# A change to a kernel

A Trainium2 kernel in raw Bass for eight cores. Each change is traced through the code before it is run; then its result is given, and at the end why.

## The inputs

From the reference program:

~~~python
kernel_name = 'mk_vit_tower_d1_tok_img768_r4_cf57db'
~~~

The reference program's inputs, by name, type and shape, before any split over the cores:

~~~text
x: float32 [32, 96, 96, 3]
L0_tok_W: float32 [768, 192]
L0_tok_b: float32 [192]
L0_tok_emb_table: float32 [38, 192]
L0_attn_w_qkv: float32 [576, 192]
L0_attn_w_proj: float32 [192, 192]
L0_attn_b_proj: float32 [192]
L0_ffn_ln1_g: float32 [192]
L0_ffn_ln1_b: float32 [192]
L0_ffn_in_proj_w: float32 [576, 192]
L0_ffn_in_proj_b: float32 [576]
L0_ffn_out_proj_w: float32 [192, 192]
L0_ffn_out_proj_b: float32 [192]
L0_ffn_ln2_g: float32 [192]
L0_ffn_ln2_b: float32 [192]
L0_ffn_router_w: float32 [8, 192]
L0_ffn_router_b: float32 [8]
L0_ffn_w1: float32 [8, 192, 768]
L0_ffn_b1: float32 [8, 768]
L0_ffn_w2: float32 [8, 768, 192]
L0_ffn_b2: float32 [8, 192]
~~~

## The kernel

This version passes the check below. Parts that the changes do not touch are left out, as marked.

~~~python
from contextlib import ExitStack
import numpy as np
import concourse.bass as bass
from concourse import mybir
F32 = mybir.dt.float32
ALU = mybir.AluOpType
ACT = mybir.ActivationFunctionType
AX = mybir.AxisListType
CORES, IMAGES, GRID, PATCH, D = 8, 32, 6, 16, 192
OWN = IMAGES // CORES
OTHERS = IMAGES - OWN
NPATCH = GRID * GRID
TOK = NPATCH + 1
S = TOK + 1
PADS = 64 - TOK
PD = PATCH * PATCH * 3
PC = PD // 128
PIECES = 3
KB = D // 2
OT = 2
PER = OWN // OT
OR = PER * S
XT = 8
XR = OTHERS * NPATCH // XT
TILES = OT + XT
TILE_ROWS = [OR] * OT + [XR] * XT
OWN_COLS = OWN * S
TR = PER * TOK
MC = OWN * TOK
COLS = OWN_COLS + OTHERS * NPATCH
H, DH = 12, 16
HU = 3
NU = H // HU
NG = NU // 2
R = HU * S
UW = 64
UNITS = IMAGES * NU
ITERS = 6
NP = H // 2
HG = H // 4
HP = 128
ALPHA = float(min(np.roots([1.0, 7.0, 15.0, 13.0]).real))
BETA = 7.0 + ALPHA
SHIFT = 13.0 / ALPHA / BETA
STEP = 0.25 * ALPHA * BETA
GROUPS = 4
E, DFF = 8, 768
FC = DFF // 128
EU = E * FC
RING = 12
H_BANKS = 6
FIRST_BLOCK = 8
BLOCKS = [range(0, FIRST_BLOCK)] + [range(j, min(j + H_BANKS, EU)) for j in range(FIRST_BLOCK, EU, H_BANKS)]
KC = D // 64
OUT_ROWS = [slice(0, 32), slice(32, TOK)]
def hidden_bank(j):
    return j % 4 if j < FIRST_BLOCK else (j - FIRST_BLOCK) % H_BANKS
SPREAD = 3
WARM_UP = 7
PE_LEAD = 109
FILL = {(0, 3): 3, (1, 3): 2, (0, 9): 7, (1, 9): 2, (0, 10): 2, (1, 12): 3}
GELU_FILL = 6
LATE = [(0, 11), (1, 11), (1, 12)]
EPS = 1e-5
SCALE = DH ** -0.5
ROOT = float(np.float32(np.sqrt(PADS)))
BIG = 3.0e38
CHUNK_TILES = 2
CHUNK_IMAGES = CHUNK_TILES * XR // NPATCH
CHUNKS = [(0, OWN, 0, OT)] + [(OWN + i * CHUNK_IMAGES, CHUNK_IMAGES, OT + i * CHUNK_TILES, CHUNK_TILES)
                              for i in range(XT // CHUNK_TILES)]
HALVES = 2
KEY_IMAGES = OWN + 2 * CHUNK_IMAGES
def key_image(img):
    return img if img < OWN else OWN + (img - OWN) % (2 * CHUNK_IMAGES)
HALF_ROWS = [slice(0, 64), slice(64, 128)]
BATCHES = [(0, OWN, g, 0) for g in range(NG)]
for chunk in range(1, len(CHUNKS)):
    first = CHUNKS[chunk][0]
    for i, n in ((0, OWN), (OWN, CHUNK_IMAGES - OWN)):
        BATCHES += [(first + i, n, g, chunk) for g in range(NG)]
def last_batch(chunk):
    return max(b for b, batch in enumerate(BATCHES) if batch[3] == chunk)
BATCH_UNITS = [n * HALVES for _, n, _, _ in BATCHES]
UNIT0 = [sum(BATCH_UNITS[:b]) for b in range(len(BATCHES))]
OWN_UNITS = OWN * NU
PAIRS = len(BATCHES) // NG
SUM_ROWS = 64 + HU * PAIRS
SUM_COLS = max(BATCH_UNITS) * S
C_ID = 0
C_SHIFT = C_ID + 128
C_W = C_SHIFT + S
C_HEAD = C_W + 1
C_ONE = C_HEAD + HU
C_HALF = C_ONE + 128
C_STACK = C_HALF + 1
C_SEL = C_STACK + 64
C_COLS = C_SEL + 64 + HU * (PAIRS - 1)
def build(nc, pat_own, pat_oth, w_tok, pos, b_tok, consts, wqk1, wv1, wproj1, bproj1, wqk2, bq2, bk2, wv2, bv2,
          wproj2, bproj2, affine, affine2, router, b_router, w1, w2, b1, b2, pick, out):
    with ExitStack() as ctx:
        embedding = ExitStack()
        scoring = ExitStack()
        def sb(name, shape, stack=ctx):
            return stack.enter_context(nc.sbuf_tensor(f"{name}_sb", shape, F32))
        def sem(name):
            return ctx.enter_context(nc.semaphore(name))
        def sems(name, n):
            return [sem(f"{name}{i}") for i in range(n)]
# ... lines 110 to 116 left out
        X = [sb(f"x_{s}", [128, NP, S]) for s in range(OWN)]
        V = [sb(f"v_{s}", [128, NP, S]) for s in range(OWN)]
        W = [sb(f"w_{s}", [128, NP, S]) for s in range(OWN)]
        gall = [sb(f"gall_{s}", [128, NP, S]) for s in range(OWN)]
        at = sb("at", [64 + S, OWN, H, S])
        ht = sb("ht", [128, RING, MC])
# ... lines 123 to 206 left out
        vs = sb("vs", [64 + S, OT, D])
        ubd = sb("ubd", [128, OWN, NP, 2 * DH])
        red = sb("red", [R, 2])
        diag, fin = sb("diag", [R, 2, R]), sb("fin", [128, 3])
        cinv = sb("cinv", [128, 1])
        idle = sb("idle", [128, 256])
        warm = sb("warm", [1, 1])
        ps = ctx.enter_context(nc.psum_tensor("ps", [128, 8, 512], F32))
# ... lines 215 to 217 left out
        u_bank = [sc_bank[0], sc_bank[1], qk_bank[0], cs_bank]
        inv_bank = [bank[0], bank[1], bank[4], qk_bank[1]]
        spread_max = bank[4][:, 256:512]
        chain_bank = [bank[0:4], bank[4:8]]
        def at2_bank(t, s):
            return chain_bank[t][(0, 3)[s % PER]]
        pair_bank = [ps[:, 2:4, :], ps[:, 6:8, :]]
        spread_bank = [bank[2], bank[5], bank[6]]
        h_bank, y_bank, out_bank = [bank[i] for i in (0, 1, 3, 4, 2, 5)], bank[7], [bank[4], bank[0]]
        tok_in, consts_in, pos_in = sems("tok_in", PIECES), sem("consts_in"), sems("pos_in", 2)
        patches_in = sems("patches_in", OT + XT)
        qk1_in, attn1_in, attn2_in, moe_in, w1_in, w2_in = (sem("qk1_in"), sem("attn1_in"), sem("attn2_in"), sem("moe_in"),
                                                           sem("w1_in"), sem("w2_in"))
        out_done = sem("out_done")
        idle_ready = sem("idle_ready")
        pos_ready, zeroed, zeroed2, cls_done = sems("pos_ready", 2), sem("zeroed"), sem("zeroed2"), sem("cls_done")
        dve_step = sem("dve_step")
        var2_done, veps2_done, rstd2_done = sems("var2_done", OT), sems("veps2_done", OT), sems("rstd2_done", OT)
        vepsu_done, rstdu_done = sems("vepsu_done", OT), sems("rstdu_done", OT)
        var_done, veps_done, rstd_done = sem("var_done"), sem("veps_done"), sem("rstd_done")
        emb_ps, h_done, xn_done, xt_ps, xt_sb = sem("emb_ps"), sem("h_done"), sem("xn_done"), sem("xt_ps"), sem("xt_sb")
        qk_ps, qk_sb = sem("qk_ps"), sem("qk_sb")
        sc_ps, sub_done, exp_done, rz_done, en_done, cs_ps = (sem("sc_ps"), sem("sub_done"), sem("exp_done"), sem("rz_done"),
                                                              sem("en_done"), sem("cs_ps"))
        an_done, at_ps, at_sb, gram_ps, gram_sb = sem("an_done"), sem("at_ps"), sem("at_sb"), sem("gram_ps"), sem("gram_sb")
        v_ps, v_sb, u_ps, u_sb = sem("v_ps"), sem("v_sb"), sem("u_ps"), sem("u_sb")
        diag_done, spread_ps, cinv_done = sem("diag_done"), sem("spread_ps"), sem("cinv_done")
        x_done, x_seen, half_ps, r_done, vw_done = (sems("x_done", OWN), sems("x_seen", OWN), sems("half_ps", OWN),
                                                    sems("r_done", OWN), sems("vw_done", OWN))
        zeroed3 = sem("zeroed3")
        bias_ps, bias_sb = sem("bias_ps"), sem("bias_sb")
        nt_ps, nt_sb, proj_ps = sem("nt_ps"), sem("nt_sb"), sem("proj_ps")
        hown_b, h2_done, u_done, ub_done, xn2_done = sem("hown_b"), sem("h2_done"), sem("u_done"), sem("ub_done"), sem("xn2_done")
        x2_ps, x2_sb, qk2_ps, qk2_sb0, qk2_sb1 = sem("x2_ps"), sem("x2_sb"), sem("qk2_ps"), sem("qk2_sb0"), sem("qk2_sb1")
        v2_ps, v2_sb = sems("v2_ps", OT), sem("v2_sb")
        sc2_ps, sub2_done, exp2_done, an2_done = sem("sc2_ps"), sem("sub2_done"), sem("exp2_done"), sem("an2_done")
        at2_ps, at2_sb, ot_ps, ot_sb, mix_ps = (sem("at2_ps"), sems("at2_sb", PER), sem("ot_ps"),
                                                          sem("ot_sb"), sem("mix_ps"))
        xp_done, xm_n, xm_ps, xm_sb, router_ps, lsh_done, pe8_done = (sem("xp_done"), sem("xm_n"), sem("xm_ps"), sem("xm_sb"),
                                                                      sem("router_ps"), sem("lsh_done"), sem("pe8_done"))
        cmb_done, cmbt_ps, cmbt_sb, cb_ps, cb_sb0, cb_sb1 = (sem("cmb_done"), sem("cmbt_ps"), sem("cmbt_sb"), sem("cb_ps"),
                                                             sem("cb_sb0"), sem("cb_sb1"))
        h_ps, gelu_done, hc_done, down_done, yt_sb, yo_ps, outs_done = (
            sem("h_ps"), sem("gelu_done"), sem("hc_done"), sem("down_done"), sems("yt_sb", OT), sem("yo_ps"),
            sem("outs_done"))
        hacc_done = sem("hacc_done")
        cmbt_zero, warm_done, v2_end, yt_zero = sem("cmbt_zero"), sem("warm_done"), sem("v2_end"), sem("yt_zero")
        block = ctx.enter_context(nc.Block())
        GROUP_PIECES = HALVES + HU
        QK_PIECES = NG * GROUP_PIECES
        class Steps:
            def __init__(self, eng, sem_):
                self.eng, self.sem, self.n = eng, sem_, 0
            def done(self, ins):
                self.n += 1
                ins.then_inc(self.sem, 1)
            def wait(self):
                self.eng.wait_ge(self.sem, self.n)
        def tokens(ap):
            return ap.rearrange("p (s n) -> p s n", n=S)[:, :, 0:TOK]
        def token_cols(t):
            return slice(t * TR, (t + 1) * TR)
        def cols(i):
            return slice(i * OR, (i + 1) * OR) if i < OT else slice(OWN_COLS + (i - OT) * XR, OWN_COLS + (i - OT + 1) * XR)
        def wide(ap, n):
            return ap.unsqueeze(2).to_broadcast([ap.shape[0], ap.shape[1], n])
        def pairs(b):
            return b[0:HP, 0:NP * S].rearrange("p (a n) -> p a n", n=S)
        def images_of(t):
            return range(t * PER, (t + 1) * PER)
        def unit_view(b, n, w=S):
            return b[0:R, 0:n * w].rearrange("p (a n) -> p a n", n=w)
        PE_ORDER = ("E0 E1 E2 T0 W4 E3 T1 Q0 T2 E4 T3 S0 Q1 E5 S1 T4 E6 S2 T5 M0 Q2 M1 E7 S3 T6 E8 S4 T7 M2 "
                    "Q3 M3 E9 S5 T8 S6 T9 M4 Q4 C0 B14 C1 C2 A0 B15 B16 B17 A1 M5 V0 V1 G0 G1 M6 G2 M7 M8 G3").split()
        DVE_ORDER = ("F0 F1 B0 F2 B1 F3 B2 B3 F4 S0 S1 B4 N0 N1 F5 S2 S3 B5 N2 N3 F6 S4 S5 B6 N4 N5 F7 S6 S7 B7 N6 N7 F8 S8 S9 "
                     "B8 N8 N9 F9 S10 S11 B9 N10 S12 S13 N11 A0 N12 N13 S14 S15 S16 S17 N14 N15 N16 N17").split()
        ACT_ORDER = ("T0 T1 Q0 T2 T3 X0 X1 Q1 T4 X2 X3 T5 X4 X5 Q2 T6 X6 X7 T7 X8 X9 Q3 T8 X10 X11 T9 X12 X13 Q4 X14 A0 "
                     "X15 A1 X16 X17 V0 G0 G1 G2 G3").split()
        POOL_ORDER = "R2 R3 R4 C0 N0 N1 R5 N2 N3 R6 N4 N5 R7 N6 N7 R8 N8 N9 R9 N10 N11 N12 N13 H0 H1 N14 N15 N16 N17".split()
        SEQUENCE = [("I", t, k) for k in range(2 * ITERS) for t in range(OT)]
        SEQUENCE += [("C", 0, 0), ("C", 0, 1), ("C", 1, 0), ("C", 1, 1)]
        for k in range(2, 11):
            SEQUENCE += [("C", 0, k), ("C", 1, k)]
        def spread_copy(copy, i):
            n = min(SPREAD, E - i * SPREAD)
            return copy(cb[:, i * SPREAD:i * SPREAD + n, :],
                        spread_bank[i][:, 0:n * MC].rearrange("p (e n) -> p e n", e=n))
        def out_features(copy, t):
            return copy(yt[:, :, t * OR:(t + 1) * OR].rearrange("p c (s n) -> p c s n", n=S)[:, :, :, 0:TOK],
                        y_bank[:, 0:KC * MC].rearrange("p (c s n) -> p c s n", c=KC, n=TOK)[:, :, t * PER:(t + 1) * PER, :])
        def run_sequence(inverse, chain):
            for kind, t, k in SEQUENCE:
                if kind == "I":
                    inverse(t, k)
                else:
                    chain(t, k)
        def run_experts(units, down, chain):
            for n, block_units in enumerate(BLOCKS):
                units(block_units)
                if n == 0:
                    for t, k in LATE:
                        chain(t, k)
                elif down:
                    down(BLOCKS[n - 1])
            if down:
                down(BLOCKS[-1])
        def run(order, steps):
            for step in order:
                steps[step[0]](int(step[1:]))
        @block.sync
        def _(sp):
# ... lines 329 to 357 left out
            for e in range(E):
                sp.dma_start(w1t[:, e, :, :, :], w1[e]).then_inc(w1_in, 16)
            sp.wait_ge(cs_ps, len(BATCHES))
            for e in range(E):
                if e == 0:
                    for s in range(OWN):
                        sp.wait_ge(half_ps[s], 2 * ITERS)
                elif e % 2 == 0:
                    sp.wait_ge((h2_done, x2_ps, sc2_ps)[e // 2 - 1], OT)
                sp.dma_start(w2t[:, e, :], w2[e]).then_inc(w2_in, 16)
            for t in range(OT):
                sp.wait_ge(outs_done, t + 1)
                for rows in OUT_ROWS:
                    sp.dma_start(out[t * PER, rows, :], outs[rows, t, :]).then_inc(out_done, 16)
            sp.wait_ge(out_done, 16 * OWN * len(OUT_ROWS))
        QK1_IN, ATTN1_IN, ATTN2_IN, MOE_IN = 16 * 2, 16 * 4, 16 * 10, 16 * 6
        @block.tensor
        def _(pe):
            mm = nc.tensor.matmul
            def tr(dst, src, n):
                return nc.tensor.transpose(dst, src, ident[0:n, 0:n])
            def keep_busy(free_bank, n):
                for _ in range(n):
                    mm(free_bank[:, 0:128], idle[:, 0:128], idle[:, 0:128], start=True, stop=True)
            def fill(free_bank, n):
                for _ in range(n):
                    mm(free_bank[:, 0:256], idle[:, 0:128], idle[:, 0:256], start=True, stop=True)
            def clear(b):
                mm(b[:, 0:NP * S], idle[:, 0:128], idle[:, 0:NP * S], start=True, stop=True)
            for _ in range(PE_LEAD):
                pe.nop(nofuse=True)
            pe.wait_ge(idle_ready, 1)
            for b in at_bank:
                fill(b[:, NP * S:], 1)
            def embed(i):
                if i > 0:
                    pe.wait_ge(patches_in[i], 16)
                if i >= 2:
                    pe.wait_ge(h_done, i - 1)
                m = TILE_ROWS[i]
                for k in range(PC):
                    if i == 0 and k % (PC // PIECES) == 0:
                        pe.wait_ge(tok_in[k // (PC // PIECES)], 32)
                    src = pt_own[:, i, k, :] if i < OT else pt_oth[:, i - OT, k, :]
                    last = mm(emb_bank[i % 2][0:m, 0:D], src, wtok[:, k, :], start=(k == 0), stop=(k == PC - 1))
                last.then_inc(emb_ps, 1)
            def turn(i):
                if i == 0:
                    pe.wait_ge(consts_in, 16)
                pe.wait_ge(xn_done, i + 1)
                if i >= 1:
                    pe.wait_ge(xt_sb, i)
                m = TILE_ROWS[i]
                tr(tr_bank[0:KB, 0:m], xn[0:m, i % 2, 0:KB], m)
                tr(tr_bank[0:KB, 128:128 + m], xn[0:m, i % 2, KB:D], m).then_inc(xt_ps, 1)
            def qk(chunk):
                first, n, t0, nt_ = CHUNKS[chunk]
                cs = slice(cols(t0).start, cols(t0 + nt_ - 1).stop)
                width = cs.stop - cs.start
                if chunk == 0:
                    pe.wait_ge(qk1_in, QK1_IN)
                pe.wait_ge(xt_sb, t0 + nt_)
                for g in range(NG):
                    if chunk >= 1:
                        pe.wait_ge(qk_sb, (chunk - 1) * QK_PIECES + (g + 1) * GROUP_PIECES)
                    for kind in range(2):
                        dst = qk_bank[g][:, kind * width:(kind + 1) * width]
                        mm(dst, wqk[0][0][:, 2 * g + kind, :], xt[:, 0, cs], start=True, stop=False)
                        last = mm(dst, wqk[0][1][:, 2 * g + kind, :], xt[:, 1, cs], start=False, stop=True)
                    last.then_inc(qk_ps, 1)
            def batch_scores(b):
                g = b % NG
                img, n, _, chunk = BATCHES[b]
                pe.wait_ge(qk_sb, QK_PIECES * chunk + GROUP_PIECES * (g + 1))
                if b == 2:
                    pe.wait_ge(cls_done, 2 * NG)
                if b >= 2:
                    pe.wait_ge(sub_done, b - 1)
                for i in range(n):
                    c = i * HALVES * S
                    last = mm(sc_bank[g][0:R, c:c + HALVES * S], qm[:, g, img + i, :, :].rearrange("p h n -> p (h n)"),
                              kt[:, g, key_image(img + i), :, :].rearrange("p k n -> p (k n)"), start=True, stop=True)
                last.then_inc(sc_ps, 1)
            def scores(pair):
                for g in range(NG):
                    batch_scores(NG * pair + g)
            def sums(pair):
                pe.wait_ge(en_done, NG * (pair + 1))
                for g, rows in enumerate(HALF_ROWS):
                    b = NG * pair + g
                    n = BATCH_UNITS[b]
                    mm(cs_bank[rows, 0:n * S], sel[pair], ex[:, UNIT0[b]:UNIT0[b] + n, :].rearrange("p u n -> p (u n)"),
                       start=(pair == 0), stop=(pair == PAIRS - 1)).then_inc(cs_ps, 1)
            def clear_inverse(s):
                if s == 0:
                    pe.wait_ge(h_done, TILES)
                if s == 2:
                    pe.wait_ge(xt_sb, TILES)
                if s == 3:
                    pe.wait_ge(qk_sb, QK_PIECES * len(CHUNKS))
                clear(inv_bank[s])
            def own_rows(s):
                return slice(s % PER * 64, s % PER * 64 + S)
            def own_at(pair):
                pe.wait_ge(an_done, 2)
                for t in range(NU):
                    for s in range(pair * PER, (pair + 1) * PER):
                        last = mm(at_bank[pair][own_rows(s), t * R:(t + 1) * R], an[:, s, t, :], ident[0:R, 0:R],
                                  start=True, stop=True)
                last.then_inc(at_ps, 1)
            def own_v(pair):
                if pair == 0:
                    pe.wait_ge(attn1_in, ATTN1_IN)
                    pe.wait_ge(qk_sb, QK_PIECES * (len(CHUNKS) - 1) + GROUP_PIECES)
                for k in range(2):
                    for s in range(pair * PER, (pair + 1) * PER):
                        last = mm(qk_bank[0][own_rows(s), pair * D:(pair + 1) * D], xt[:, k, s * S:(s + 1) * S], wv[0][k][:, :],
                                  start=(k == 0), stop=(k == 1))
                last.then_inc(v_ps, 1)
            def own_gram(s):
                pe.wait_ge(at_sb, 1 if s == 0 else OT)
                if s >= 2:
                    pe.wait_ge(gram_sb, s - 1)
                for h in range(H):
                    p, rows = h // 2, slice(h % 2 * 64, h % 2 * 64 + S)
                    last = mm(emb_bank[s % 2][rows, p * S:(p + 1) * S], at[own_rows(s), s // PER, h, :],
                              at[own_rows(s), s // PER, h, :], start=True, stop=True)
                last.then_inc(gram_ps, 1)
            def own_u(s):
                if s < 2:
                    pe.wait_ge(sub_done, len(BATCHES) - 1 + s)
                if s == 0:
                    pe.wait_ge(v_sb, 1)
                for h in range(H):
                    p, rows = h // 2, slice(h % 2 * 64, h % 2 * 64 + S)
                    last = mm(u_bank[s][rows, p * DH:(p + 1) * DH], at[own_rows(s), s // PER, h, :], vs[own_rows(s), s // PER, h * DH:(h + 1) * DH],
                              start=True, stop=True)
                last.then_inc(u_ps, 1)
            run(PE_ORDER, {"W": lambda n: fill(cs_bank, n), "E": embed, "T": turn, "Q": qk, "S": scores, "M": sums, "A": own_at, "G": own_gram, "V": own_v,
                           "C": clear_inverse, "B": batch_scores})
            pe.wait_ge(sub_done, len(BATCHES))
            fill(sc_bank[1], 1)
            pe.wait_ge(diag_done, 2)
            mm(spread_max[:, 0:2 * R], ones[0:R, :], diag[:, :, :].rearrange("p a n -> p (a n)"), start=True, stop=True)\
                .then_inc(spread_ps, 1)
            for s in range(PER):
                own_u(s)
            clear_inverse(OWN - 1)
            def taken(sem_, n):
                pe.wait_ge(sem_, n)
                pe.sem_inc(sem_, -n)
            def products(s, left, right, seen=None):
                for h in range(H):
                    p, half, rows = h // 2, HALF_ROWS[h % 2], slice(h % 2 * 64, h % 2 * 64 + S)
                    last = mm(inv_bank[s][rows, p * S:(p + 1) * S], left[half, p, :], right[half, p, :], start=True, stop=True)
                    if h == 0 and seen:
                        last.then_inc(seen, 1)
                last.then_inc(half_ps[s], 1)
            def square(s):
                taken(x_done[s], 1)
                products(s, X[s], X[s], x_seen[s])
            def multiply(s):
                taken(vw_done[s], 2)
                products(s, V[s], W[s])
            def project(src, l, t, dst):
                n = (NG, HG)[l]
                for g in range(n):
                    last = mm(dst, src[:, t, g, :], wproj[l][:, g, :], start=(g == 0), stop=(g == n - 1))
                return last
            def features(t, dst):
                tr(dst[0:KB, 0:OR], xn2[:, t, 0:KB], OR)
                return tr(dst[0:KB, OR:2 * OR], xn2[:, t, KB:D], OR)
            def values2(t, i):
                tok = slice((t * PER + i) * S, (t * PER + i + 1) * S)
                dst = chain_bank[t][1][0:S, i * D:(i + 1) * D]
                mm(dst, x2[0][:, tok], wv[1][0][:, :], start=True, stop=False)
                mm(dst, x2[1][:, tok], wv[1][1][:, :], start=False, stop=True).then_inc(v2_ps[t], 1)
            def chain(t, k):
                C = chain_bank[t]
                tok = slice(t * OR, (t + 1) * OR)
                images = range(t * PER, (t + 1) * PER)
                if k == 0:
# ... lines 540 to 542 left out
                    for s in images:
                        for p in range(NP):
                            g, j = p // 3, p % 3
                            c = g * OR + s % PER * S
                            last = mm(C[0][j * 32:(j + 1) * 32, c:c + S], ubd[0:64 + S, s, p, :], X[s][0:64 + S, p, :], start=True, stop=True)
                    last.then_inc(nt_ps, 1)
                    if t == 0:
# ... lines 550 to 554 left out
                if k == 1 and t == 1:
                    pe.wait_ge(attn2_in, ATTN2_IN)
                    for g in range(HG):
                        last = mm(C[2][0:OR, 0:D], bv[:, g, :], wproj[1][:, g, :], start=(g == 0), stop=(g == HG - 1))
                    last.then_inc(bias_ps, 1)
                if k == 3:
                    pe.wait_ge(xn2_done, t + 1)
                    features(t, C[0]).then_inc(x2_ps, 1)
                if k == 4:
# ... lines 564 to 566 left out
                    for g in range(NG):
                        if t == 1 and g == 0:
                            pe.wait_ge(bias_sb, 1)
                        for kind in range(2):
                            dst = C[2 + g][:, kind * OR:(kind + 1) * OR]
                            mm(dst, wqk[1][0][:, 2 * g + kind, :], x2[0][:, tok], start=True, stop=False)
                            last = mm(dst, wqk[1][1][:, 2 * g + kind, :], x2[1][:, tok], start=False, stop=True)
                        last.then_inc(qk2_ps, 1)
                if k == 5:
                    for g, ready in enumerate((qk2_sb0, qk2_sb1)):
# ... lines 577 to 579 left out
                        for s in images:
                            c = s % PER * HALVES * S
                            last = mm(C[2 + g][0:R, c:c + HALVES * S], qm2[:, g, s, :, :].rearrange("p h n -> p (h n)"),
                                      kt2[:, g, s, :, :].rearrange("p k n -> p (k n)"), start=True, stop=True)
                    last.then_inc(sc2_ps, 1)
                    if t == OT - 1:
# ... lines 586 to 593 left out
                if k == 7:
# ... lines 595 to 599 left out
                    for s in images:
                        for h in range(H):
                            c = h // 4 * OR + s % PER * S
                            last = mm(C[2][h % 4 * 32:(h % 4 + 1) * 32, c:c + S], v2[0:TOK, s, h * DH:h * DH + 32], at[0:TOK, s, h, :],
                                      start=True, stop=True)
                    last.then_inc(ot_ps, 1)
                if k == 8:
# ... lines 607 to 613 left out
                if k == 10:
# ... lines 615 to 617 left out
                    for c in range(KC):
                        last = mm(C[2][0:TR, 0:E], xm[0:64, c, token_cols(t)], wr[:, c, :], start=(c == 0), stop=(c == KC - 1))
                    last.then_inc(router_ps, 1)
                if k == 11:
                    pe.wait_ge(cmb_done, t + 1)
                    tr(C[2][0:E, 0:TR], cmb[0:TR, t, :], TR).then_inc(cmbt_ps, 1)
                if k == 12:
                    pe.wait_ge(cmbt_sb, OT)
                    for e in range(E):
                        i = e % SPREAD * MC
                        last = mm(spread_bank[e // SPREAD][:, i:i + MC], pickt[:, e, :], cmbt[:, :], start=True, stop=True)
                        if e % SPREAD == SPREAD - 1 or e == E - 1:
                            last.then_inc(cb_ps, 1)
            def hidden(units):
                for j in range(units.start, units.stop, 2):
# ... lines 633 to 640 left out
                    elif j >= 4:
                        pe.wait_ge(gelu_done, j + 2 - (4 if j < FIRST_BLOCK + 4 else H_BANKS))
                    for c in range(KC):
                        for i, rows in enumerate(HALF_ROWS):
                            last = mm(h_bank[hidden_bank(j + i)][:, 0:MC], w1t[rows, e, f // 2, c, :], xm[rows, c, :],
                                      start=(c == 0), stop=(c == KC - 1))
                            if c == KC - 1:
                                last.then_inc(h_ps, 1)
            def down(units):
                if units.start == 0:
                    pe.wait_ge(w2_in, 16 * E)
                    for c in range(KC):
                        mm(y_bank[0:64, c * MC:(c + 1) * MC], b2t[:, c * 64:(c + 1) * 64], cmbt[:, :],
                           start=(c == 0), stop=False)
                for j in range(units.start, units.stop, 2):
                    pe.wait_ge(hc_done, j + 2)
                    for c in range(KC):
                        for i, rows in enumerate(HALF_ROWS):
                            e, f = (j + i) // FC, (j + i) % FC
                            last = mm(y_bank[rows, c * MC:(c + 1) * MC], w2t[:, e, f * D + c * 64:f * D + (c + 1) * 64],
                                      ht[:, (j + i) % RING, :], start=(j == 0 and i == 1 and c == 0), stop=(j + 2 == EU and c == KC - 1))
                            if c == KC - 1:
# ... lines 663 to 668 left out
            def busy_chain(t, k):
                keep_busy(y_bank if k > 9 else bank[3], FILL.get((t, k), 0))
                chain(t, k)
            run_sequence(lambda t, k: None, busy_chain)
            run_experts(hidden, down, busy_chain)
            for t in range(OT):
                pe.wait_ge(yt_sb[t], 1)
                tok = slice(t * OR, (t + 1) * OR)
                for c in range(KC):
                    last = mm(out_bank[t][0:OR, c * 64:(c + 1) * 64], yt[:, c, tok], stack, start=True, stop=True)
                last.then_inc(yo_ps, 1)
        @block.scalar
        def _(act):
            def copy(dst, src, scale=1.0):
                return nc.scalar.activation(dst, src, ACT.Copy, scale=scale)
            def turned(i):
                act.wait_ge(xt_ps, i + 1)
                m = TILE_ROWS[i]
                copy(xt[:, :, cols(i)], tr_bank[0:KB, 0:256].rearrange("p (k n) -> p k n", k=2)[:, :, 0:m]).then_inc(xt_sb, 1)
            def qk(chunk):
                first, n, _, _ = CHUNKS[chunk]
                toks = (0, S) if chunk == 0 else (1, TOK)
                width = n * (toks[1] - toks[0])
                if chunk == 0:
# ... lines 693 to 696 left out
                for g in range(NG):
                    act.wait_ge(qk_ps, chunk * NG + g + 1)
                    keys, queries = [qk_bank[g][:, i * width:(i + 1) * width].rearrange("p (b n) -> p b n", b=n) for i in range(2)]
                    for half, rows in enumerate(HALF_ROWS):
                        place = key_image(first)
                        copy(kt[rows, g, place:place + n, half, toks[0]:toks[1]], keys[rows]).then_inc(qk_sb, 1)
                    for h in range(HU):
                        copy(qm[:, g, first:first + n, h, toks[0]:toks[1]], queries, head[h]).then_inc(qk_sb, 1)
            def exp(b):
                act.wait_ge(sub_done, b + 1)
                part = ex[:, UNIT0[b]:UNIT0[b] + BATCH_UNITS[b], :]
                nc.scalar.activation(part, part, ACT.Exp, scale=SCALE).then_inc(exp_done, 1)
            def own_at(pair):
                act.wait_ge(at_ps, pair + 1)
                copy(at[0:64 + S, pair, :, :], at_bank[pair][0:64 + S, 0:H * S].rearrange("p (h n) -> p h n", n=S)).then_inc(at_sb, 1)
            def own_v(_):
                act.wait_ge(v_ps, OT)
                copy(vs[:, :, :], qk_bank[0][0:64 + S, 0:OT * D].rearrange("p (s n) -> p s n", s=OT)).then_inc(v_sb, 1)
            def own_g(s):
                act.wait_ge(gram_ps, s + 1)
                copy(gall[s][0:HP, :, :], pairs(emb_bank[s % 2])).then_inc(gram_sb, 1)
            def own_u(s):
                if s == 0:
                    act.wait_ge(zeroed3, 1)
                act.wait_ge(u_ps, s + 1)
                for h in range(2):
                    rows = slice(h * 64, h * 64 + S)
                    copy(ubd[rows, s, :, h * DH:(h + 1) * DH],
                         u_bank[s][rows, 0:NP * DH].rearrange("p (a n) -> p a n", n=DH)).then_inc(u_sb, 1)
            run(ACT_ORDER, {"T": turned, "Q": qk, "X": exp, "A": own_at, "V": own_v, "G": own_g})
            def inverse(t, k):
                if t == k == 0:
                    act.wait_ge(cinv_done, 1)
                    act.wait_ge(gram_sb, OWN)
                    for s in (1, 3):
                        copy(X[s][0:HP, :, :], gall[s][0:HP, :, :], cinv[0:HP, :]).then_inc(x_done[s], 1)
                    for s in range(PER):
                        own_u(s)
                if k % 2 == 1:
                    for s in images_of(t):
                        act.wait_ge(half_ps[s], k + 1)
                        copy(X[s][0:HP, :, :], pairs(inv_bank[s]), STEP).then_inc(x_done[s], 1)
            def affine_out(dst, src, c, done):
                nc.scalar.activation(dst, src, ACT.Identity, bias=aff[:, c + 1:c + 2], scale=aff[:, c:c + 1]).then_inc(done, 1)
            def chain(t, k):
                C = chain_bank[t]
                tok = slice(t * OR, (t + 1) * OR)
                images = slice(t * PER, (t + 1) * PER)
                if k == 0:
                    act.wait_ge(nt_ps, t + 1)
                    copy(nt[:, t, :, :], C[0][0:KB, 0:NG * OR].rearrange("p (g n) -> p g n", g=NG)).then_inc(nt_sb, 1)
                    if t == 0:
                        own_u(PER)
# ... lines 750 to 769 left out
                if k == 6:
                    if t == 0:
                        for i in range(OT):
                            act.wait_ge(v2_ps[i], PER)
                            copy(v2[:, i * PER:(i + 1) * PER, 0:D],
                                 chain_bank[i][1][0:S, 0:PER * D].rearrange("p (s n) -> p s n", s=PER)).then_inc(v2_sb, 1)
                    act.wait_ge(at2_ps, PER * t + 1)
                    copy(at[0:TOK, t * PER, :, :], at2_bank(t, 0)[0:TOK, 0:H * S].rearrange("p (h n) -> p h n", n=S))\
                        .then_inc(at2_sb[0], 1)
                if k == 7:
                    act.wait_ge(ot_ps, t + 1)
                    copy(ot[:, t, :, :], C[2][:, 0:HG * OR].rearrange("p (g n) -> p g n", g=HG)).then_inc(ot_sb, 1)
                if k == 9:
                    act.wait_ge(xm_ps, t + 1)
# ... lines 784 to 792 left out
                if k == 11:
                    act.wait_ge(cmbt_ps, t + 1)
                    if t == 0:
                        act.wait_ge(cmbt_zero, 1)
                    copy(cmbt[0:E, token_cols(t)], C[2][0:E, 0:TR]).then_inc(cmbt_sb, 1)
                if k == 12:
                    for i in range(0, -(-E // SPREAD), 2):
                        act.wait_ge(cb_ps, i + 1)
                        spread_copy(copy, i).then_inc(cb_sb0, 1)
            def gelu(units):
                for j in units:
                    e, f = j // FC, j % FC
                    act.wait_ge(h_ps, j + 1)
                    if j >= RING:
                        act.wait_ge(down_done, j - RING + 1)
                    nc.scalar.activation(ht[:, j % RING, :], h_bank[hidden_bank(j)][:, 0:MC], ACT.Gelu, bias=b1t[:, e, f:f + 1])\
                        .then_inc(gelu_done, 1)
            run_sequence(inverse, chain)
            nc.scalar.activation(warm[:, :], idle[0:1, 0:1], ACT.Gelu).then_inc(warm_done, 1)
            act.wait_ge(warm_done, 1)
            run_experts(gelu, None, chain)
            act.wait_ge(down_done, EU)
            act.wait_ge(yt_zero, 1)
            for t in range(OT):
                out_features(copy, t).then_inc(yt_sb[t], 1)
            for t in range(OT):
                act.wait_ge(outs_done, t + 1)
# ... lines 820 to 822 left out
        def _(dve):
            VE = nc.vector
            st = Steps(dve, dve_step)
            def front(i):
                m = TILE_ROWS[i]
                pattern = 0 if i < OT else 1 + (i - OT) % 2
                h = hown[:, i, :] if i < OT else hx[:, i % 2, :]
                dve.wait_ge(emb_ps, i + 1)
                if i in (0, OT):
                    dve.wait_ge(pos_ready[i // OT], 1)
                if i >= OT + 2:
                    dve.wait_ge(xn_done, i - 1)
                VE.tensor_tensor(h, emb_bank[i % 2][0:m, 0:D], posb[0:m, pattern, :], ALU.add).then_inc(h_done, 1)
                dve.wait_ge(h_done, i + 1)
                st.done(VE.bn_stats(stats[0:m, i % 2, :], h))
                st.wait()
                VE.bn_aggr(mv[0:m, i % 2, :], stats[0:m, i % 2, :]).then_inc(var_done, 1)
            def back(i):
                m, p = TILE_ROWS[i], i % 2
                h = hown[:, i, :] if i < OT else hx[:, p, :]
                dve.wait_ge(rstd_done, i + 1)
                if i >= 2:
                    dve.wait_ge(xt_ps, i - 1)
                VE.tensor_scalar(xn[0:m, p, :], h, mv[0:m, p, 0:1], rstd[0:m, p:p + 1], ALU.subtract, ALU.mult).then_inc(xn_done, 1)
            def shift(b):
                n, u0 = BATCH_UNITS[b], UNIT0[b]
                src = unit_view(sc_bank[b % 2], n)
                dve.wait_ge(sc_ps, b + 1)
                st.done(VE.tensor_reduce(mx[:, u0:u0 + n], src, axis=AX.X, op=ALU.max))
                st.wait()
                VE.tensor_tensor(ex[:, u0:u0 + n, :], src, wide(mx[:, u0:u0 + n], S), ALU.subtract).then_inc(sub_done, 1)
            def norm(b):
                n, u0 = BATCH_UNITS[b], UNIT0[b]
                us = slice(u0, u0 + n)
                dve.wait_ge(exp_done, b + 1)
                st.done(VE.tensor_reduce(zs[:, us], ex[:, us, :], axis=AX.X, op=ALU.add))
                st.wait()
                st.done(VE.scalar_tensor_tensor(zr[:, us], ex[:, us, S - 1], float(PADS - 1), zs[:, us], ALU.mult, ALU.add))
                st.wait()
                VE.reciprocal(rz[:, us], zr[:, us]).then_inc(rz_done, 1)
                dve.wait_ge(rz_done, b + 1)
                st.done(VE.tensor_tensor(rowsum[:, us], zr[:, us], rz[:, us], ALU.mult))
            def own_a(_):
                dve.wait_ge(consts_in, 16)
                for g in range(NG):
                    dve.wait_ge(en_done, g + 1)
                    units = ex[:, UNIT0[g]:UNIT0[g] + BATCH_UNITS[g], :].rearrange("p (s k) n -> p s k n", k=HALVES)
                    st.done(VE.tensor_scalar(an[:, :, g * HALVES:(g + 1) * HALVES, :], units, wcol, None, ALU.mult))
                st.wait()
                for g in range(NG):
                    pad = an[:, :, g * HALVES:(g + 1) * HALVES, S - 1]
                    VE.tensor_scalar(pad, pad, ROOT, None, ALU.mult).then_inc(an_done, 1)
            def own_u(s):
                dve.wait_ge(zeroed3, 1)
                dve.wait_ge(u_ps, s + 1)
                for h in range(2):
                    rows = slice(h * 64, h * 64 + S)
                    VE.tensor_copy(ubd[rows, s, :, h * DH:(h + 1) * DH],
                                   u_bank[s][rows, 0:NP * DH].rearrange("p (a n) -> p a n", n=DH)).then_inc(u_sb, 1)
            VE.memset(idle[:, :], 0.0).then_inc(idle_ready, 1)
            st.done(VE.memset(red[:, :], 0.0))
            run(DVE_ORDER, {"F": front, "B": back, "S": shift, "N": norm, "A": own_a})
            st.wait()
            st.done(VE.tensor_reduce(red[:, 0:1], rowsum[:, :], axis=AX.X, op=ALU.max))
            st.wait()
            VE.tensor_scalar(diag[:, 0, :], ident[0:R, 0:R], red[:, 0:1], None, ALU.mult).then_inc(diag_done, 1)
            dve.wait_ge(cs_ps, len(BATCHES))
            st.done(VE.tensor_reduce(red[0:SUM_ROWS, 1:2], cs_bank[0:SUM_ROWS, 0:SUM_COLS], axis=AX.X, op=ALU.max))
            st.wait()
# ... lines 892 to 901 left out
            def inverse(t, k):
                n = k // 2
                if t == k == 0:
                    dve.wait_ge(gram_sb, OWN)
                    for s in (0, 2):
                        VE.tensor_scalar(X[s][0:HP, :, :], gall[s][0:HP, :, :], cinv[0:HP, :], None, ALU.mult).then_inc(x_done[s], 1)
                if k % 2 == 0:
                    for s in images_of(t):
                        dve.wait_ge(half_ps[s], k + 1)
                        VE.scalar_tensor_tensor(W[s][0:HP, :, :], pairs(inv_bank[s]), 1.0 / ALPHA, X[s][0:HP, :, :],
                                                ALU.mult, ALU.add).then_inc(vw_done[s], 1)
                        dve.wait_ge(r_done[s], n + 1)
                        VE.scalar_tensor_tensor(V[s][0:HP, :, :], pairs(inv_bank[s]), -1.0 / BETA, V[s][0:HP, :, :],
                                                ALU.mult, ALU.add).then_inc(vw_done[s], 1)
            def moments(t, src, after_, count):
                dve.wait_ge(after_, count)
                st.done(VE.bn_stats(stat2[:, t, :], src))
                st.wait()
                VE.bn_aggr(mv2[:, t, :], stat2[:, t, :]).then_inc(var2_done[t], 1)
            def normalize(t, dst, src, rs, rs_done, nth, done):
                dve.wait_ge(rs_done, nth)
                VE.tensor_scalar(dst, src, mv2[:, t, 0:1], rs[:, t:t + 1], ALU.subtract, ALU.mult).then_inc(done, 1)
            def chain(t, k):
                C = chain_bank[t]
# ... lines 926 to 1010 left out
            def weigh(units):
                if units.start == 0:
                    dve.wait_ge(cb_sb0, 2)
                    dve.wait_ge(cb_sb1, 1)
                for j in units:
                    dve.wait_ge(gelu_done, j + 1)
                    VE.tensor_tensor(ht[:, j % RING, :], ht[:, j % RING, :], cb[:, j // FC, :], ALU.mult).then_inc(hc_done, 1)
# ... lines 1018 to 1026 left out
        def _(pool):
            G = nc.gpsimd
            def inv_sqrt(dst, ve, var, nth, var_done, veps_done, rstd_done, factor=None, eps=EPS):
                pool.wait_ge(var_done, nth)
                if factor:
                    G.tensor_scalar(ve, var, factor, eps, ALU.mult, ALU.add).then_inc(veps_done, 1)
                else:
                    G.tensor_scalar(ve, var, eps, None, ALU.add).then_inc(veps_done, 1)
                pool.wait_ge(veps_done, nth)
                G.tensor_tensor(dst, ve, minus_half[0:dst.shape[0], :], ALU.pow).then_inc(rstd_done, 1)
            def tile(i):
                m, p = TILE_ROWS[i], i % 2
                inv_sqrt(rstd[0:m, p:p + 1], veps[0:m, p:p + 1], mv[0:m, p, 1:2], i + 1, var_done, veps_done, rstd_done)
            def softmax(b):
                us = slice(UNIT0[b], UNIT0[b] + BATCH_UNITS[b])
                pool.wait_ge(rz_done, b + 1)
                G.tensor_tensor(ex[:, us, :], ex[:, us, :], wide(rz[:, us], S), ALU.mult).then_inc(en_done, 1)
            def class_token(_):
                pool.wait_ge(qk_sb, QK_PIECES)
                for g in range(NG):
                    G.tensor_copy(qm[:, g, OWN:, :, 0], qm[:, g, 0, :, 0].unsqueeze(1).to_broadcast([128, OTHERS, HU]))\
                        .then_inc(cls_done, 1)
                    G.tensor_copy(kt[:, g, OWN:, :, 0], kt[:, g, 0, :, 0].unsqueeze(1).to_broadcast([128, KEY_IMAGES - OWN, HALVES])).then_inc(cls_done, 1)
# ... lines 1050 to 1061 left out
            def residual(t):
                if t == 0:
                    pool.wait_ge(attn1_in, ATTN1_IN)
                pool.wait_ge(xn_done, t + 1)
                G.tensor_tensor(hown[:, t, :], hown[:, t, :], bproj[0][:, :], ALU.add).then_inc(hown_b, 1)
            run(POOL_ORDER, {"R": tile, "C": class_token, "N": softmax, "H": residual})
            def inverse(t, k):
                if k % 2 == 0:
                    for s in images_of(t):
                        pool.wait_ge(x_seen[s], k // 2 + 1)
                        G.tensor_tensor(V[s][0:HP, :, :], X[s][0:HP, :, :], shift_eye.unsqueeze(1).to_broadcast([HP, NP, S]), ALU.add)\
                            .then_inc(r_done[s], 1)
            def chain(t, k):
# ... lines 1075 to 1093 left out
def core_images(c):
    return [(c * OWN + i) % IMAGES for i in range(IMAGES)]
def kernel(**inputs):
# ... lines 1097 to 1101 left out
    def by_feature(rows):
        return rows.reshape(rows.shape[0], PC, 128).transpose(2, 1, 0)
# ... lines 1104 to 1116 left out
    consts[:, C_STACK:C_STACK + 64] = np.tile(np.eye(64, dtype=f), (2, 1))
# ... lines 1118 to 1128 left out
    UF = HU * DH
    def qk_columns(w):
        o = np.zeros((w.shape[1], 2 * NG, 128), f)
        for g in range(NG):
            for kind in range(2):
                for half in range(2):
                    r0 = (1 - kind) * D + (2 * g + half) * UF
                    o[:, 2 * g + kind, half * 64:half * 64 + UF] = w[r0:r0 + UF].T
        return o
    def qk_layout(w):
        return qk_columns(w)
    def v_dense(w):
        return w[2 * D:].T
    def proj_dense(w):
        return w.T.reshape(NG, KB, D).transpose(1, 0, 2)
    def by_head(rows):
        o = np.zeros((4, 32, HG, rows.shape[1]), f)
        o[:, 0:DH] = rows.reshape(HG, 4, DH, rows.shape[1]).transpose(1, 2, 0, 3)
        return o.reshape(128, HG, rows.shape[1])
# ... lines 1148 to 1157 left out
    for n, name in enumerate(("g", "b")):
# ... lines 1159 to 1161 left out
        for c in range(KC):
            affine2[:, 2 * c + n] = np.tile(v2[c * 64:(c + 1) * 64], 2)
# ... lines 1164 to 1166 left out
    shared = {
        "w_tok": a["L0_tok_W"].reshape(PC, 128, D).transpose(1, 0, 2), "pos": pos, "b_tok": b_tok, "consts": consts,
        "wqk1": qk_layout(wq), "wv1": v_dense(wq), "wproj1": proj_dense(a["L0_attn_w_proj"]),
        "bproj1": np.tile(a["L0_attn_b_proj"], (OR, 1)),
        "wqk2": qk_layout(wi), "bq2": bq2, "bk2": bk2, "wv2": v_dense(wi),
        "bv2": by_head(np.tile(bi[2 * D:, None], (1, OR))),
        "wproj2": by_head(a["L0_ffn_out_proj_w"].T), "bproj2": np.tile(a["L0_ffn_out_proj_b"], (OR, 1)), "affine": affine,
        "affine2": affine2, "router": a["L0_ffn_router_w"].T.reshape(KC, 64, E).transpose(1, 0, 2), "b_router": np.tile(a["L0_ffn_router_b"], (OR, 1)),
# ... lines 1175 to 1189 left out
    aps = {k: nc.dram_tensor(k, v.shape, F32, kind="ExternalInput").ap() for k, v in in_maps[0].items()}
    out = nc.dram_tensor("out", (OWN, TOK, D), F32, kind="ExternalOutput").ap()
# ... lines 1192 to 1195 left out
~~~

## The check

Each version is built for the chip and then run in the instruction-level simulator with its race detector on. The run must end, and the outputs must be finite and agree with the reference within bounds. A version can fail by a data race, a semaphore race, a deadlock, NaN or inf, wrong values, a read of memory that it has not written, or a refusal by the build. The simulator fills memory that was never written with NaN and refuses most reads of bytes that still belong to an earlier tile. The race detector takes semaphore waits and drains, with what follows from them, as order. Queue order serves between TensorE's matmuls and transposes, except in the row-tile case below; on another engine it does not order a compute instruction's write after an earlier compute instruction's read, whatever the distance. It also counts as data races, when nothing orders them, two engines on one PSUM bank and 32-partition quadrant, reads included; two matmuls from different row tiles of one tiling mode into one bank and quadrant; and two Pool instructions in which different Q7 cores both read or both write the same 16 partitions, the cores being counted from each operand's start partition. A wait on an engine's compute instruction covers its earlier compute instructions. Most reads of SBUF or PSUM bytes last written under another tensor's name are refused, padding included.

## Change 1, to the kernel above

~~~diff
--- before.py
+++ after.py
@@ -57,7 +57,7 @@
     return j % 4 if j < FIRST_BLOCK else (j - FIRST_BLOCK) % H_BANKS
 SPREAD = 3
 WARM_UP = 7
-PE_LEAD = 109
+PE_LEAD = 125
 FILL = {(0, 3): 3, (1, 3): 2, (0, 9): 7, (1, 9): 2, (0, 10): 2, (1, 12): 3}
 GELU_FILL = 6
 LATE = [(0, 11), (1, 11), (1, 12)]
@@ -240,6 +240,7 @@
         sc_ps, sub_done, exp_done, rz_done, en_done, cs_ps = (sem("sc_ps"), sem("sub_done"), sem("exp_done"), sem("rz_done"),
                                                               sem("en_done"), sem("cs_ps"))
         an_done, at_ps, at_sb, gram_ps, gram_sb = sem("an_done"), sem("at_ps"), sem("at_sb"), sem("gram_ps"), sem("gram_sb")
+        cleared = sem("cleared")
         v_ps, v_sb, u_ps, u_sb = sem("v_ps"), sem("v_sb"), sem("u_ps"), sem("u_sb")
         diag_done, spread_ps, cinv_done = sem("diag_done"), sem("spread_ps"), sem("cinv_done")
         x_done, x_seen, half_ps, r_done, vw_done = (sems("x_done", OWN), sems("x_seen", OWN), sems("half_ps", OWN),
@@ -288,11 +289,11 @@
         def unit_view(b, n, w=S):
             return b[0:R, 0:n * w].rearrange("p (a n) -> p a n", n=w)
         PE_ORDER = ("E0 E1 E2 T0 W4 E3 T1 Q0 T2 E4 T3 S0 Q1 E5 S1 T4 E6 S2 T5 M0 Q2 M1 E7 S3 T6 E8 S4 T7 M2 "
-                    "Q3 M3 E9 S5 T8 S6 T9 M4 Q4 C0 B14 C1 C2 A0 B15 B16 B17 A1 M5 V0 V1 G0 G1 M6 G2 M7 M8 G3").split()
+                    "Q3 M3 E9 S5 T8 S6 T9 M4 Q4 M5 B14 V0 B15 B16 A0 B17 A1 M6 V1 G0 G1 G2 M7 M8 G3").split()
         DVE_ORDER = ("F0 F1 B0 F2 B1 F3 B2 B3 F4 S0 S1 B4 N0 N1 F5 S2 S3 B5 N2 N3 F6 S4 S5 B6 N4 N5 F7 S6 S7 B7 N6 N7 F8 S8 S9 "
                      "B8 N8 N9 F9 S10 S11 B9 N10 S12 S13 N11 A0 N12 N13 S14 S15 S16 S17 N14 N15 N16 N17").split()
-        ACT_ORDER = ("T0 T1 Q0 T2 T3 X0 X1 Q1 T4 X2 X3 T5 X4 X5 Q2 T6 X6 X7 T7 X8 X9 Q3 T8 X10 X11 T9 X12 X13 Q4 X14 A0 "
-                     "X15 A1 X16 X17 V0 G0 G1 G2 G3").split()
+        ACT_ORDER = ("T0 T1 Q0 T2 T3 X0 X1 Q1 T4 X2 X3 T5 X4 X5 Q2 T6 X6 X7 T7 X8 X9 Q3 T8 X10 X11 T9 Z0 Z1 Z2 X12 X13 Q4 Z3 X14 "
+                     "X15 A0 X16 X17 A1 V0 G0 G1 G2 G3").split()
         POOL_ORDER = "R2 R3 R4 C0 N0 N1 R5 N2 N3 R6 N4 N5 R7 N6 N7 R8 N8 N9 R9 N10 N11 N12 N13 H0 H1 N14 N15 N16 N17".split()
         SEQUENCE = [("I", t, k) for k in range(2 * ITERS) for t in range(OT)]
         SEQUENCE += [("C", 0, 0), ("C", 0, 1), ("C", 1, 0), ("C", 1, 1)]
@@ -382,8 +383,6 @@
             def fill(free_bank, n):
                 for _ in range(n):
                     mm(free_bank[:, 0:256], idle[:, 0:128], idle[:, 0:256], start=True, stop=True)
-            def clear(b):
-                mm(b[:, 0:NP * S], idle[:, 0:128], idle[:, 0:NP * S], start=True, stop=True)
             for _ in range(PE_LEAD):
                 pe.nop(nofuse=True)
             pe.wait_ge(idle_ready, 1)
@@ -448,18 +447,12 @@
                     n = BATCH_UNITS[b]
                     mm(cs_bank[rows, 0:n * S], sel[pair], ex[:, UNIT0[b]:UNIT0[b] + n, :].rearrange("p u n -> p (u n)"),
                        start=(pair == 0), stop=(pair == PAIRS - 1)).then_inc(cs_ps, 1)
-            def clear_inverse(s):
-                if s == 0:
-                    pe.wait_ge(h_done, TILES)
-                if s == 2:
-                    pe.wait_ge(xt_sb, TILES)
-                if s == 3:
-                    pe.wait_ge(qk_sb, QK_PIECES * len(CHUNKS))
-                clear(inv_bank[s])
             def own_rows(s):
                 return slice(s % PER * 64, s % PER * 64 + S)
             def own_at(pair):
                 pe.wait_ge(an_done, 2)
+                if pair == 0:
+                    pe.wait_ge(cleared, OWN - 1)
                 for t in range(NU):
                     for s in range(pair * PER, (pair + 1) * PER):
                         last = mm(at_bank[pair][own_rows(s), t * R:(t + 1) * R], an[:, s, t, :], ident[0:R, 0:R],
@@ -494,7 +487,7 @@
                               start=True, stop=True)
                 last.then_inc(u_ps, 1)
             run(PE_ORDER, {"W": lambda n: fill(cs_bank, n), "E": embed, "T": turn, "Q": qk, "S": scores, "M": sums, "A": own_at, "G": own_gram, "V": own_v,
-                           "C": clear_inverse, "B": batch_scores})
+                           "B": batch_scores})
             pe.wait_ge(sub_done, len(BATCHES))
             fill(sc_bank[1], 1)
             pe.wait_ge(diag_done, 2)
@@ -502,7 +495,7 @@
                 .then_inc(spread_ps, 1)
             for s in range(PER):
                 own_u(s)
-            clear_inverse(OWN - 1)
+            pe.wait_ge(cleared, OWN)
             def taken(sem_, n):
                 pe.wait_ge(sem_, n)
                 pe.sem_inc(sem_, -n)
@@ -723,7 +716,11 @@
                     rows = slice(h * 64, h * 64 + S)
                     copy(ubd[rows, s, :, h * DH:(h + 1) * DH],
                          u_bank[s][rows, 0:NP * DH].rearrange("p (a n) -> p a n", n=DH)).then_inc(u_sb, 1)
-            run(ACT_ORDER, {"T": turned, "Q": qk, "X": exp, "A": own_at, "V": own_v, "G": own_g})
+            def clear(s):
+                if s < 2:
+                    act.wait_ge(h_done, TILES)
+                copy(inv_bank[s][32:64, 0:NP * S], idle[32:64, 0:NP * S]).then_inc(cleared, 1)
+            run(ACT_ORDER, {"Z": clear, "T": turned, "Q": qk, "X": exp, "A": own_at, "V": own_v, "G": own_g})
             def inverse(t, k):
                 if t == k == 0:
                     act.wait_ge(cinv_done, 1)
~~~

### Trace

1. Hunks in order.
   - `PE_LEAD` 109→125 adds nops on TensorE.
   - New semaphore `cleared`.
   - `PE_ORDER` drops C0, C1 and C2 and moves M5, B14, V0, A0 and M6. `ACT_ORDER` adds Z0 to Z3 and moves A0 and A1.
   - `clear(b)` and `clear_inverse` leave TensorE, with their waits on `h_done`, `xt_sb` and `qk_sb`.
   - `own_at(0)` waits `cleared` ≥ 3, and the tail waits ≥ 4.
   - ScalarE gains `clear(s)`, a copy of `idle[32:64, 0:228]` into `inv_bank[s][32:64, 0:228]`.

2. Sizes: S = 38, NP*S = 228, OR = 76, XR = 126, TILES = 10. There are 9 pairs, so 18 batches. QK_PIECES is 2*(2+3) = 10 and there are 5 chunks. `inv_bank = [bank[0], bank[1], bank[4], qk_bank[1]]`. Lines 215 to 217, which name the remaining banks, are left out. The removed waits show what used each bank before: `h_done` for `inv_bank[0]` (embedding), `xt_sb` for `inv_bank[2]` (transposes), `qk_sb` for `inv_bank[3]`.

3. Legality of the new copy. The operands are fp32, start partition 32, 32 rows. ScalarE writes 4-byte dtypes to PSUM, as the Trainium skill allows in "PSUM — Partial Sum Buffer". `idle` is zeroed by a VectorE memset that raises `idle_ready`. ScalarE never waits on it directly, but T0 waits on `xt_ps`, which follows TensorE's `pe.wait_ge(idle_ready, 1)`. The source is therefore written and ordered.

4. Can the new orders deadlock?
   - ScalarE Z0 waits `h_done` ≥ 10. F9 supplies it after E9, and E9 precedes S5 on TensorE.
   - M5 waits `en_done` ≥ 12. N11 on VectorE needs X11, which precedes the Z entries. S12 and S13 stand before N11 and need B12 and B13, issued in TensorE's S6, before M5.
   - B14 waits `sub_done` ≥ 13, B15 waits 14, B16 waits 15, B17 waits 16. For their own waits VectorE's S14 and S15 need only B14 and B15; before them in `DVE_ORDER` stand N12 and N13, which need X12 and X13.
   - TensorE A0 waits `an_done` 2 and `cleared` 3. VectorE's A0 stands after N11 and needs `en_done` 2.
   - ScalarE A0 now stands after X15 and A1 after X17. B17 precedes TensorE A1, so X17 can run. G0 and G1 wait `at_sb` 1 and 2, and ScalarE V0 needs `v_ps` 2, from V1 before G0.
   
   No cycle appears.

5. Semaphore counts. `cleared` is raised only by ScalarE, by 1, four times (Z0 to Z3). The wait at 3 covers s = 0, 1, 2 and the wait at 4 covers Z3. One engine increments it in order, so no wait can be met by the wrong clear.

6. M5 and V0 earlier. `sums(5)` continues the `cs_bank` group with start=False, and the pairs still run 0 to 8. V0 writes `qk_bank[0]` after `qk_sb` ≥ 45, which is chunk 4's g = 0 pieces. Both copies of `qk_bank[0]` are behind that wait, so the bank is free.

7. Z0 and Z1. Is the embedding bank still in use? `act.wait_ge(h_done, TILES)` covers VectorE's last read and, through `emb_ps`, the last embedding matmul. The later `own_at(0)` waits for 3, which orders these two writes before TensorE uses the banks. That pair holds.

8. Z3 on `qk_bank[1]`. ScalarE's `qk(4)` at g = 1 reads `keys` and `queries` from `qk_bank[1]`: width is 7*36 = 252, keys in columns 0:252 and queries in 252:504. Each copy raises `qk_sb`, reaching 50. The next ScalarE instruction is Z3, writing `qk_bank[1][32:64, 0:228]`. The keys copy for rows 0:64 reads exactly rows 32:63, columns 0:227.
   
   Does ScalarE wait between them? For s = 3, `if s < 2:` is false, so no wait is issued. The removed TensorE clear had `pe.wait_ge(qk_sb, QK_PIECES * len(CHUNKS))`. Could an earlier wait imply 46? The last before Z3 is `qk_ps` ≥ 10, from matmuls that precede the read. The write-after-read pair has only ScalarE queue order, which the stated detector does not accept for that engine. These names are all printed, so the overlap does not depend on the hidden bank map.

9. Z2 on `bank[4]`. The removed wait `xt_sb` ≥ TILES points to the transpose bank. T9's copy reads its rows 0:96 and columns 0:126 and 128:254, raising `xt_sb` to 10. Z0's wait on `h_done` 10 depends on F9, which does not follow T9's copy, and Z2 itself waits for nothing. This looks like the same unordered write after read, subject to the hidden definition of `tr_bank`.

10. Coverage of the narrower clear. The old matmul wrote all 128 partitions, while the copy writes only 32:64. Products fill rows 0:38 and 64:102, leaving 38:64 and 102:128. The first gap is cleared, but the second is not. `pairs` reads `b[0:HP...]` with HP = 128, and `products` contracts over `HALF_ROWS[1]`, partitions 64:128.
    
    In the embedding banks the last tiles leave rows up to 125, columns 0:192, with old data. On the printed lines, nothing writes rows 102:128, columns 192:228 there, since the opening fill starts at column 228. For `bank[4]`, transposes reach only row 95, and the printed spread matmul writes columns 256 upward. So `gall` or the first inverse read would take NaN or stale numbers into X, V and W. This is a second fault, later on ScalarE than Z3.

11. Tail: `pe.wait_ge(cleared, OWN)` stands before the first `products`, so Z3 is ordered before TensorE's writes. `PE_LEAD` only delays TensorE's start and orders nothing.

12. Weighing. The counts, the schedule and operand legality hold. Two faults remain: Z3 (and probably Z2) overwriting a bank that ScalarE's own preceding copy reads with no semaphore wait, and the uncleared partitions 102:128. The first exists on every schedule by the stated order rule and precedes the gram copies in `ACT_ORDER`. The forecast is a data race at the new clears, with NaN from never-written PSUM as the runner-up.

Verdict before the run: it fails with a data race (chance of passing: 4 in 100).

### Result

The version failed with a data race.

~~~text
RaceCondition: Single-core race (core 0)
WRITE(ps) without proper synchronization with prior op READ(ps) which is Activation instruction #62, but this WRITE is only synchronized with Activation instructions through #59.
Prior Instruction I-1486 : ACT Activation wait:S[xt_ps]>=10 out=[dt.float32@xt_sb_set+1034:[[2320, 96], [1160, 2], [1, 126]]] in=[dt.float32@ps_set+2048:[[4096, 96], [128, 2], [1, 126]], 0, 1, 0] func=ActivationFunctionType.Copy  update:S[xt_sb]++1
Current Instruction I-1491 : ACT Activation out=[dt.float32@ps_set+133120:[[4096, 32], [1, 228]]] in=[dt.float32@idle_sb_set+8192:[[256, 32], [1, 228]], 0, 1, 0] func=ActivationFunctionType.Copy  update:S[cleared]++1
~~~

## Trying a fix

Step 9 found it. I-1491 is Z2 on `bank[4]`; I-1486, Activation #62, is T9's copy with `xt_ps` >= 10, and the cover ends at #59. Supply an `xt_sb` wait; mend steps 8 and 10 too with a `qk_sb` wait and all 128 rows.

~~~diff
--- before.py
+++ after.py
@@ -720,5 +720,9 @@
                 if s < 2:
                     act.wait_ge(h_done, TILES)
-                copy(inv_bank[s][32:64, 0:NP * S], idle[32:64, 0:NP * S]).then_inc(cleared, 1)
+                if s == 2:
+                    act.wait_ge(xt_sb, TILES)
+                if s == 3:
+                    act.wait_ge(qk_sb, QK_PIECES * len(CHUNKS))
+                copy(inv_bank[s][:, 0:NP * S], idle[:, 0:NP * S]).then_inc(cleared, 1)
             run(ACT_ORDER, {"Z": clear, "T": turned, "Q": qk, "X": exp, "A": own_at, "V": own_v, "G": own_g})
             def inverse(t, k):
~~~

T9 raises `xt_sb` to 10 and Q4 raises `qk_sb` to 50 before Z2 and Z3, so both waits are met and order the reads. Clearing 128 rows also zeroes 102:128, which `pairs` and `products` read. The wider writes touch the same banks and quadrants after their last users, and TensorE waits on `cleared`. The left-out DMA waits and bank names remain the risk, with the reordered steps a smaller one. Chance of passing: 86 in 100.

The patched version passed the check.

The run confirms that the patched version passes the check; it was not run on a chip. The patch cures the race with completion waits and keeps the clears on ScalarE: Z2 now waits for T9's copy to complete, and Z3 for Q4's copies. The forecast's "same banks and quadrants" is false: the narrow write touched one quadrant of each bank, the wide one touches four. No run tested the `qk_sb` wait or the widening alone.

## Why change 1 failed

The check's own rule decides: queue order on ScalarE does not order a write after an earlier read. Before the change the clear ran on TensorE behind `pe.wait_ge(xt_sb, TILES)`. Whether a chip is harmed by this pair is unclear: Z0 and Z1 stand between T9's copy and Z2 on the same queue, so the `xt_sb` wait may do no more than satisfy the check. The Trainium skill's page "ScalarE: Activation LUTs" says back-to-back ACTIVATEs overlap by about 93 ns, but this does not show a later write overtaking an earlier read.

The trace in hindsight. The forecast was right. Step 9 found the reported pair, and the message settles its doubt: `tr_bank` is bank 4. Step 12 put Z3 first, as "Z3 (and probably Z2) overwriting a bank"; the pair met first involves Z2, which precedes Z3 in `ACT_ORDER`.

Step 1 is false in counting B14 among the moved entries of `PE_ORDER`: M5, V0, A0 and M6 move, and B14 keeps its place.

Step 6 is false in "Both copies of `qk_bank[0]`": five copies read it, two of keys and three of queries. Step 8 is false in "reads exactly rows 32:63, columns 0:227": that copy reads rows 0:64, columns 0:252, which contain the written part.

Steps 7 and 9, and step 10 for the embedding banks and `bank[4]`, rested on left-out bank definitions. The patched version clears all rows, so step 10's gap at rows 102:128 is gone; its effect alone was not run. Z3's race alone was also not run.

To carry over. When a PSUM clear moves from TensorE to ScalarE, check that each clear is still ordered after the bank's last reader by a completion wait, the old one or another that implies it, or, where that reader is ScalarE itself, by such a wait or an explicit drain, and that the clear still covers every partition that is read later and that nothing else writes.
